# A change to a kernel

A Trainium2 kernel in raw Bass. Each change is traced through the code before it is run; then its result is given, and at the end why.

## The inputs

From the reference program:

~~~python
kernel_name = 'mk_macaron_d2_jaxref_r8_700f4f'
~~~

The reference program's inputs, by name, type and shape:

~~~text
L0_attn_x: float32 [4, 1024, 128]
L0_attn_weight: float32 [2048, 128]
L0_ffn_router_w: float32 [128, 64]
L0_ffn_shared_gate_w: float32 [128, 64]
L0_ffn_shared_up_w: float32 [128, 64]
L0_ffn_shared_down_w: float32 [64, 128]
L0_ffn_expert_gate_k: float32 [64, 128, 64]
L0_ffn_expert_up_k: float32 [64, 128, 64]
L0_ffn_expert_down_k: float32 [64, 64, 128]
L1_attn_Wq: float32 [128, 128]
L1_attn_Wk: float32 [128, 128]
L1_attn_Wv: float32 [128, 128]
L1_attn_gate_W: float32 [128, 128]
L1_attn_gate_b: float32 [128]
L1_attn_p_W: float32 [128, 128]
L1_attn_p_b: float32 [128]
L1_attn_clock_W: float32 [128, 1]
L1_attn_clock_b: float32 [1]
L1_attn_out_W: float32 [128, 128]
L1_attn_out_b: float32 [128]
L1_attn_ln1_g: float32 [128]
L1_attn_ln1_b: float32 [128]
L1_attn_ln2_g: float32 [128]
L1_attn_ln2_b: float32 [128]
L1_attn_mlp_W1: float32 [128, 512]
L1_attn_mlp_b1: float32 [512]
L1_attn_mlp_W2: float32 [512, 128]
L1_attn_mlp_b2: float32 [128]
L1_ffn_wf: float32 [128, 128]
L1_ffn_uf: float32 [128, 128]
L1_ffn_bf: float32 [128]
L1_ffn_wi: float32 [128, 128]
L1_ffn_ui: float32 [128, 128]
L1_ffn_bi: float32 [128]
L1_ffn_wc: float32 [128, 128]
L1_ffn_uc: float32 [128, 128]
L1_ffn_bc: float32 [128]
L1_ffn_wo: float32 [128, 128]
L1_ffn_uo: float32 [128, 128]
L1_ffn_bo: float32 [128]
L1_ffn_in_c: float32 [128]
~~~

## The kernel

This version passes the check below. Parts that the changes do not touch are left out, as marked.

~~~python
import math
from contextlib import ExitStack
import concourse.bass as bass
from concourse import mybir
from concourse.alu_op_type import AluOpType as ALU
F32 = mybir.dt.float32
F32R = mybir.dt.float32r
ACT = mybir.ActivationFunctionType
ds = bass.ds
P = 128
BATCH, T = 4, 1024
TOKENS = BATCH * T
BANK = 512
CHUNKS = TOKENS // BANK
HALVES = T // BANK
EPS = 1e-5
EXPERTS, HIDDEN, TOP = 64, 64, 8
PAIRS = EXPERTS * HIDDEN // P
GROUP = 4
GROUPS = PAIRS // GROUP
COLS = GROUP * P
PARTS = 3
LAG = 3
BODIES = CHUNKS // 2
HEADS, HEAD = 16, 8
TILES = T // P
def sb_in(ctx, nc):
    def sb(name, shape, dt=F32):
        return ctx.enter_context(nc.sbuf_tensor(name, shape, dt))
    return sb
def sems_in(ctx, nc, tag):
    handles = []
    def sem(name):
        handles.append(nc.alloc_semaphore(name=f"{tag}_{name}"))
        return handles[-1]
# ... lines 36 to 40 left out
def after(eng, sem, count):
    if isinstance(count, int) and count <= 0:
        return
    eng.wait_ge(sem, count)
# ... lines 45 to 47 left out
def f(ap):
    return ap.bitcast(F32)
# ... lines 50 to 52 left out
def product(pe, out, w, x, first=True, last=True):
    (w_hi, w_lo), (x_hi, x_lo) = w, x
    pe.matmul(out, w_lo, x_hi, start=first, stop=False, skip_group_check=True)
    pe.matmul(out, w_hi, x_lo, start=False, stop=False, skip_group_check=True)
    return pe.matmul(out, w_hi, x_hi, start=False, stop=last, skip_group_check=True)
def load_constants(nc, loads, exact):
    with ExitStack() as ctx:
        sem = sems_in(ctx, nc, "constants")
# ... lines 61 to 80 left out
    sb = sb_in(ctx, nc)
# ... lines 82 to 85 left out
class Norm:
    CENTERED, VARIANCE = 0, 4
    CENTERS, VARIANCES = 4, 2
    RING, SCALES = 4, 3
    VECTOR_LOWS = (0, 2, 5, 7)
    def __init__(self, sb, sem, tag, psum, consts, x, n_hi, n_lo, affine=None, keep=None,
                 splits=(), late_splits=(), raws=None, loads=(), copies=None, copied=None, x_dram=None):
        self.early, splits = len(splits), [*splits, *late_splits]
        self.psum, self.consts, self.x, self.n_hi, self.n_lo = psum, consts, x, n_hi, n_lo
        self.affine, self.keep, self.splits, self.loads = affine, keep, splits, loads
        self.copies, self.copied, self.x_dram = copies, copied, x_dram
# ... lines 97 to 102 left out
        self.log_ready, self.scale_ready, self.scaled_ready = sem("norm_log"), sem("norm_scale"), sem("norm_scaled")
# ... lines 104 to 111 left out
        self.logs_taken = self.log_ready if keep is None else self.both_log_ready
        self.raws = raws or [sb(f"{tag}_raw{i}", [P, hi.shape[1]])[:, :] for i, (_, hi, _) in enumerate(splits)]
        self.raw_loaded = [sem(f"norm_raw_loaded{i}") for i in range(len(splits))]
        self.tiles_loaded, self.split_high, self.split_low = (
            sem("norm_tiles_loaded"), sem("norm_split_high"), sem("norm_split_low"))
        self.x_loaded = [sem(f"norm_x_loaded{c}") for c in range(CHUNKS if x_dram is not None else 0)]
    def chunk(self, c):
        return slice(c * BANK, (c + 1) * BANK)
    def wait_low(self, eng, c):
        who = "vector" if c in self.VECTOR_LOWS else "pool"
        eng.wait_ge(self.low_ready[who], sum((i in self.VECTOR_LOWS) == (c in self.VECTOR_LOWS) for i in range(c + 1)))
    def wait_weights(self, eng, count=None):
        eng.wait_ge(self.split_low, self.early if count is None else count)
    def wait_banks(self, eng):
        eng.wait_ge(self.scaled_ready, CHUNKS)
        eng.wait_ge(self.logs_taken, CHUNKS)
    def take_low(self, eng, who, c):
        eng.wait_ge(self.high_ready, c + 1)
        eng.tensor_tensor(self.n_lo[:, self.chunk(c)], self.normal[:, c % self.RING, :], f(self.n_hi[:, self.chunk(c)]),
                          ALU.subtract).then_inc(self.low_ready[who], 1)
    def sync(self, sp):
        for c, arrived in enumerate(self.x_loaded):
            sp.dma_start(self.x[:, self.chunk(c)], self.x_dram[:, self.chunk(c)]).then_inc(arrived, 16)
        for raw, (source, _, _), arrived in zip(self.raws, self.splits, self.raw_loaded):
# ... lines 136 to 138 left out
        if self.copies is not None:
            for c in range(CHUNKS):
                self.wait_low(sp, c)
                for to, part in self.copies:
                    sp.dma_start(to[:, self.chunk(c)], f((self.n_hi, self.n_lo)[part][:, self.chunk(c)])
# ... lines 144 to 150 stand in the diff
            after(pe, self.scaled_ready, c - self.CENTERS + 1)
            pe.matmul(self.psum[:, self.CENTERED + c % self.CENTERS, :], self.consts["center"], self.x[:, self.chunk(c)],
                      start=True, stop=True).then_inc(self.difference_ready, 1)
        def variance(c):
            pe.wait_ge(self.squares_ready, c + 1)
            after(pe, self.logs_taken, c - self.VARIANCES + 1)
            pe.matmul(self.psum[:, self.VARIANCE + c % self.VARIANCES, :], self.consts["inv"], self.squares[:, c % 3, :],
                      start=True, stop=True).then_inc(self.variance_ready, 1)
        for c in range(CHUNKS + 1):
            if c < CHUNKS:
# ... lines 161 to 167 stand in the diff
            act.activation(self.squares[:, c % 3, :], self.psum[:, self.CENTERED + c % self.CENTERS, :],
                           ACT.Square).then_inc(self.squares_ready, 1)
        def take_logs(c):
            variance = self.psum[:, self.VARIANCE + c % self.VARIANCES, :]
            act.wait_ge(self.variance_ready, c + 1)
            act.activation(self.logs[:, c % 2, :], variance, ACT.Ln, bias=self.consts["eps"]).then_inc(self.log_ready, 1)
            if self.keep is not None:
                act.activation(self.both_logs[:, c % 2, :], variance, ACT.Ln, scale=1.0 + EPS,
                               bias=self.consts["columns"]["eps_squared"]).then_inc(self.both_log_ready, 1)
        def take_scales(c):
            after(act, self.scaled_ready, c - self.SCALES + 1)
            act.wait_ge(self.log_ready, c + 1)
# ... lines 180 to 186 left out
        for c in range(CHUNKS + 2):
            if c < CHUNKS:
                square(c)
            if c >= 2:
# ... lines 191 to 197 stand in the diff
            if c >= self.RING:
                self.wait_low(dve, c - self.RING)
# ... lines 200 to 211 left out
        for c in range(CHUNKS + 1):
            if c < CHUNKS:
                scaled(c)
# ... lines 215 to 223 stand in the diff
            pool.tensor_copy(hi, raw).then_inc(self.split_high, 1)
            pool.wait_ge(self.split_high, i + 1)
            pool.tensor_tensor(lo, raw, f(hi), ALU.subtract).then_inc(self.split_low, 1)
        for i in range(self.early):
            split(i)
# ... lines 229 to 234 stand in the diff
    with ExitStack() as ctx:
        norm = Norm(sb_in(ctx, nc), sems_in(ctx, nc, tag), tag, *args, **kinds)
        with nc.Block() as block:
            @block.sync
            def _(sp):
                norm.sync(sp)
            @block.tensor
            def _(pe):
                norm.tensor(pe)
            @block.scalar
            def _(act):
                norm.scalar(act)
            @block.vector
            def _(dve):
                norm.vector(dve)
            @block.gpsimd
            def _(pool):
                norm.gpsimd(pool)
def route_and_share(nc, tag, psum, consts, router, weights, n_hi, n_lo, mask_dram, x, spread_body, mixture):
    identity = consts["identity"]
    gate, up, down = weights
    with ExitStack() as ctx:
        sb, sem = sb_in(ctx, nc), sems_in(ctx, nc, tag)
        norm, experts = mixture(sb, sem)
# ... lines 259 to 269 left out
        hi = sb(f"{tag}_hi", [P, 2, BANK], F32R)
        lo = sb(f"{tag}_lo", [P, 2, BANK], F32R)
        logits_ready, affinity_ready, turned, best_found = sem("logits"), sem("affinity"), sem("turned"), sem("best")
# ... lines 273 to 279 left out
        LOGITS, MASK, TURNED, GATE, UP = 0, 1, 2, 4, 6
# ... lines 281 to 283 left out
        with nc.Block() as block:
            @block.sync
            def _(sp):
# ... lines 287 to 298 left out
                for stored in mask_stored:
                    sp.wait_ge(stored, 16 * CHUNKS // MASKS)
                experts.sync(sp)
            @block.tensor
            def _(pe):
# ... lines 304 to 307 left out
                def turn_affinity(c, j):
                    pe.wait_ge(affinity_ready, c + 1)
                    for q in range(4):
                        turn = pe.transpose(psum[:, TURNED + j, q * P:(q + 1) * P],
                                            affinity[:, j, q * P:(q + 1) * P], identity)
                    turn.then_inc(turned, 1)
                def down_product(c, j):
                    pe.wait_ge(low_ready, c + 1)
                    product(pe, psum[:, DOWN + j, :], down, (hi[:, j, :], lo[:, j, :])).then_inc(down_ready, 1)
# ... lines 317 to 320 left out
                def step(c, j, last):
                    if not last:
                        logits(c + 1, 1 - j)
                    if c > 0:
                        shared(c, j)
                    if not last:
                        turn_affinity(c + 1, 1 - j)
                    if last:
                        norm.wait_weights(pe, norm.early + PARTS)
                        experts.unit_products(pe, 0, 0, 0, 0, 0)
                    if c > 0:
                        down_product(c - 1, 1 - j)
                    after(pe, mask_ready, c)
                    wait_apart(pe, routed_ready, c + 1, pe_passed)
                    for q in range(4):
                        turn = pe.transpose(psum[0:EXPERTS, MASK, q * P:(q + 1) * P], routed[:, j, q, :], identity)
                    turn.then_inc(routed_turned, 1)
# ... lines 338 to 351 left out
            def _(act):
# ... lines 353 to 360 left out
                def step(c, j, last):
                    if not last:
                        affinities(c + 1, 1 - j)
                    if c > 0:
                        copy_mask(c - 1, 1 - j)
                    act.wait_ge(up_ready, c + 1)
                    after(act, silu_ready, c - 1)
                    act.activation(share[:, j, :], psum[:, GATE + j, :], ACT.Sigmoid).then_inc(share_ready, 1)
                    if last:
                        copy_mask(c, j)
                    act.wait_ge(hidden_ready, c + 1)
                    after(act, down_ready, c - 1)
                    act.copy(hi[:, j, :], hidden[:, j, :]).then_inc(high_ready, 1)
# ... lines 374 to 380 left out
            def _(dve):
# ... lines 382 to 408 left out
                def step(c, j, last):
                    pick(c, j)
                    if not (isinstance(c, int) and c == 0):
                        leave(c - 1, 1 - j)
                    dve.wait_ge(share_ready, c + 1)
                    dve.scalar_tensor_tensor(out=silu[:, j, :], in0=share[:, j, :], scalar=0.25,
                                             in1=psum[:, GATE + j, :], op0=ALU.mult,
                                             op1=ALU.mult).then_inc(silu_ready, 1)
                    dve.wait_ge(silu_ready, c + 1)
                    after(dve, low_ready, c - 1)
                    dve.tensor_tensor(hidden[:, j, :], silu[:, j, :], psum[:, UP + j, :],
                                      ALU.mult).then_inc(hidden_ready, 1)
# ... lines 421 to 427 left out
            def _(pool):
                def step(c, j, last):
                    pool.wait_ge(high_ready, c + 1)
                    pool.tensor_tensor(lo[:, j, :], hidden[:, j, :], f(hi[:, j, :]), ALU.subtract).then_inc(low_ready, 1)
# ... lines 432 to 435 left out
class Experts:
# ... lines 437 to 439 left out
        self.psum, self.weights, self.raw, self.w, self.n, self.x = psum, weights, raw, w, n, x
        self.spread, self.spread_loaded, self.spread_body = spread, spread_loaded, spread_body
        self.hi, self.lo, self.hidden, self.weighted = (tiles[name] for name in ("hi", "lo", "hidden", "weighted"))
# ... lines 443 to 455 left out
    def sync(self, sp):
        def load_weights(group, m):
            after(sp, self.low_split, PARTS * (group - 1))
            at = group % GROUPS * COLS
# ... lines 460 to 466 left out
    def unit_products(self, pe, group, pair, j, p, n):
        (w_hi, w_lo), (n_hi, n_lo), side = self.w, self.n, group % 2
        tokens = slice((2 * pair + j) * BANK, (2 * pair + j + 1) * BANK)
        cols = slice(p * P, (p + 1) * P)
        after(pe, self.hidden_ready, n - 1)
        for part, bank in ((0, self.GATE), (1, self.UP)):
# ... lines 473 to 475 left out
    def tensor(self, pe, done):
        units = list(self.units())
        w_hi, w_lo = self.w
        def down(m):
            group, pair, j, p = units[m]
            side, cols = group % 2, slice(p * P, (p + 1) * P)
# ... lines 482 to 484 left out
            product(pe, self.psum[:, self.DOWN + j, :], (w_hi[:, side, 2, cols], w_lo[:, side, 2, cols]),
                    (self.hi[:, p, :], self.lo[:, p, :]), first=p == 0, last=p == GROUP - 1).then_inc(self.down_done, 1)
# ... lines 487 to 496 left out
    def scalar(self, act):
        def high(n):
            act.wait_ge(self.hidden_ready, n + 1)
            after(act, self.down_done, n - (GROUP - 1))
            act.copy(self.hi[:, n % GROUP, :], self.hidden[:, n % 2, :]).then_inc(self.high_ready, 1)
        for n, (group, pair, j, p) in enumerate(self.units()):
            gate = self.psum[:, self.GATE + p % 2, :]
            act.wait_ge(self.up_ready, n + 1)
            act.activation(gate, gate, ACT.Silu).then_inc(self.silu_ready, 1)
            if n > 0:
                high(n - 1)
        high(GROUPS * self.PER - 1)
    def vector(self, dve, first_units_done):
# ... lines 510 to 514 left out
        w_hi = self.w[0]
# ... lines 516 to 537 left out
        add(GROUPS * CHUNKS)
        dve.wait_ge(self.added, GROUPS * CHUNKS)
    def gpsimd(self, pool):
        w_hi, w_lo = self.w
        for n, (group, pair, j, p) in enumerate(self.units()):
            pool.wait_ge(self.high_ready, n + 1)
            pool.tensor_tensor(self.lo[:, p, :], self.hidden[:, p % 2, :], f(self.hi[:, p, :]),
                               ALU.subtract).then_inc(self.low_ready, 1)
            if p == 0 and j == 1 and pair > 0 and group + 1 < GROUPS:
                pool.wait_ge(self.high_split, group * PARTS + pair)
                side = 1 - group % 2
                pool.tensor_tensor(w_lo[:, side, pair - 1, :], self.raw[:, side, pair - 1, :],
                                   f(w_hi[:, side, pair - 1, :]), ALU.subtract).then_inc(self.low_split, 1)
def moe_layer(nc, tag, psum, consts, dram, x, x_dram=None):
    with ExitStack() as ctx:
        sb = sb_in(ctx, nc)
        n_hi, n_lo = sb(f"{tag}_n_hi", [P, TOKENS], F32R), sb(f"{tag}_n_lo", [P, TOKENS], F32R)
        mask_dram = nc.dram_tensor(f"{tag}_mask", (EXPERTS, TOKENS), F32, kind="Internal").ap()
        w_hi = sb(f"{tag}_w_hi", [P, 2, PARTS, COLS], F32R)
        w_lo = sb(f"{tag}_w_lo", [P, 2, PARTS, COLS], F32R)
        spread = sb(f"{tag}_spread", [P, 2, GROUP, 2 * BANK])
        sem = sems_in(ctx, nc, f"{tag}_spread")
        spread_loaded = [sem("loaded_even"), sem("loaded_odd")]
        by_expert = mask_dram.rearrange("(g p i) t -> i g p t", i=2, p=GROUP)
        def spread_body(eng, body):
            group, tokens = body // BODIES, slice(body % BODIES * 2 * BANK, (body % BODIES + 1) * 2 * BANK)
# ... lines 564 to 567 left out
        with ExitStack() as small:
            names = ("router", "shared_gate", "shared_up", "shared_down")
            parts, splits = matrices(nc, small, tag, dram, names)
            first_group = [(dram[name][:, 0:COLS], w_hi[:, 0, m, :], w_lo[:, 0, m, :])
                           for m, name in enumerate(("gate", "up", "down"))]
            def mixture(sb, sem):
                raw = sb(f"{tag}_raw", [P, 2, PARTS, COLS])
                raws = [sb(f"{tag}_raw_{name}", [P, P])[:, :] for name in names] + [raw[:, 0, m, :] for m in range(PARTS)]
                with ExitStack() as scratch:
                    norm = Norm(sb_in(scratch, nc), sem, f"{tag}_norm", psum, consts, x, n_hi[:, :], n_lo[:, :],
                                splits=splits, late_splits=first_group, raws=raws, x_dram=x_dram)
                tiles = {"lo": sb(f"{tag}_e_lo", [P, GROUP, BANK], F32R), "weighted": sb(f"{tag}_weighted", [P, 2, BANK]),
                         "hidden": sb(f"{tag}_e_hidden", [P, 2, BANK]), "hi": sb(f"{tag}_e_hi", [P, GROUP, BANK], F32R)}
                return norm, Experts(sem, psum, [dram[name] for name in ("gate", "up", "down")], raw, tiles,
                                     (w_hi, w_lo), (n_hi, n_lo), x, spread, spread_loaded, spread_body)
            route_and_share(nc, f"{tag}_route", psum, consts, parts["router"], [parts[name] for name in names[1:]],
                            n_hi, n_lo, mask_dram, x, spread_body, mixture)
def head_attention(nc, tag, psum, consts, dram, x):
# ... lines 586 to 601 stand in the diff
        e = sb(f"{tag}_e", [P, 4, T])
        sums = sb(f"{tag}_sums", [P, 2, TILES])
        inverse = sb(f"{tag}_inverse", [P, 2, 32])
        inverse_rows = sb(f"{tag}_inverse_rows", [P, 2, 32])
        scale = sb(f"{tag}_scale", [P, 2, T])
# ... lines 607 to 614 stand in the diff
        cleared = sem("cleared")
        scale_loaded = [sem("scale_even"), sem("scale_odd")]
        out_done, scaled_ready, u_high, u_low = sem("out"), sem("scaled"), sem("u_high"), sem("u_low")
        sum_done, added = sem("sum_done"), sem("added")
        HEAD_LOADS = 8
# ... lines 620 to 629 stand in the diff
            if h % HEADS == 0:
                eng.wait_ge(copied[h // HEADS], BATCH_COPIED)
            for i, order in enumerate(orders):
                for g in range(4):
                    row = 32 * g + i * 2 * HEAD
                    eng.dma_start(f(tile[row:row + 2 * HEAD, h % 2, :]),
                                  parts_dram[dims, order:order + 2, at]).then_inc(loaded[h % 2], 16)
# ... lines 637 to 648 stand in the diff
                        sp.dma_start(inverse_dram[h % 2, :].rearrange("(s b i) -> b s i", b=P // 32, i=32)[b],
                                     inverse_rows[b * 32:b * 32 + TILES, h % 2, :]).then_inc(inverse_stored, 16)
                    sp.wait_ge(inverse_stored, 16 * (P // 32) * (h + 1))
                    after(sp, scaled_ready, (h - 1) * HALVES)
                    sp.dma_start(scale[:, h % 2, :], inverse_dram[h % 2:h % 2 + 1, :].to_broadcast([P, T])
# ... lines 654 to 669 stand in the diff
                        last = product(pe, psum[:, SUM + half, :], (w_hi[:, cols], w_lo[:, cols]),
                                       (u_hi[:, g % 2, half, :], u_lo[:, g % 2, half, :]),
                                       first=g % HEADS == 0, last=g % HEADS == HEADS - 1)
                    last.then_inc(sum_done, 1)
                def scores(h, s):
                    if s == 0:
                        pe.wait_ge(left_loaded[h % 2], 16 * HEAD_LOADS * (h // 2 + 1))
                        pe.wait_ge(right_loaded[h % 2], 16 * HEAD_LOADS * (h // 2 + 1))
                    after(pe, exp_done, h * TILES + s)
                    for tile in (s, s + 1):
                        for half in range(HALVES):
                            g = 2 * (tile % 2) + half
                            rows = slice(32 * g, 32 * (g + 1))
                            last = pe.matmul(psum[:, SCORES + g, :], left[rows, h % 2, tile * P:(tile + 1) * P],
                                             right[rows, h % 2, half * BANK:(half + 1) * BANK], start=True, stop=True)
                        last.then_inc(scores_done, 1)
                def weighted_rows(h, s):
                    pe.wait_ge(low, (h * TILES + s) // 2 + 1)
                    at_v = slice(h // HEADS * T + s * P, h // HEADS * T + (s + 1) * P)
                    for half in range(HALVES):
                        at = slice(half * BANK, (half + 1) * BANK)
                        if s == 0:
                            after(pe, scaled_ready, (h - 1) * HALVES + half + 1)
# ... lines 693 to 714 stand in the diff
                    add_head(g)
            @block.scalar
            def _(act):
                def u_highs(g):
                    after(act, sum_done, g - 1)
# ... lines 720 to 728 stand in the diff
                    after(act, low, n // 2 - 1)
                    wide = psum[:, SCORES + 2 * (s % 2):SCORES + 2 * (s % 2) + 2, :].rearrange("p a b -> p (a b)")
                    act.activation(e[:, s % 4, :], wide, ACT.Exp, scale=HEAD ** -0.5,
                                   accum_out=sums[:, h % 2, s:s + 1]).then_inc(exp_done, 1)
# ... lines 733 to 740 stand in the diff
                u_highs(COUNT - 1)
            @block.vector
            def _(dve):
                def invert(g):
                    dve.wait_ge(exp_done, (g + 1) * TILES)
                    dve.reciprocal(inverse[:, g % 2, 0:TILES], sums[:, g % 2, :]).then_inc(divided, 1)
# ... lines 747 to 749 left out
                def scale_sums(g):
                    dve.wait_ge(scale_loaded[g % 2], 16 * (g // 2 + 1))
                    dve.wait_ge(out_done, (g + 1) * TILES)
# ... lines 753 to 756 left out
                def u_lows(g):
                    for half in range(HALVES):
                        dve.wait_ge(u_high, g * HALVES + half + 1)
                        dve.tensor_tensor(u_lo[:, g % 2, half, :], u[:, half, :], f(u_hi[:, g % 2, half, :]),
                                          ALU.subtract).then_inc(u_low, 1)
                def add_batch(b):
                    dve.wait_ge(sum_done, (b + 1) * HEADS)
# ... lines 764 to 780 stand in the diff
                    dve.wait_ge(dve_high, n // 2 + 1)
                    dve.wait_ge(act_high, n // 2 + 1)
                    dve.tensor_tensor(e_lo[:, s:s + 2, :], e[:, s % 4:s % 4 + 2, :], f(e_hi[:, s:s + 2, :]),
                                      ALU.subtract).then_inc(low, 1)
                    if s == TILES - 2:
                        invert(h)
                    if s == TILES - 2 and h >= 1:
                        u_lows(h - 1)
                    if s == 2 and h > HEADS and h % HEADS == 2:
                        add_batch(h // HEADS - 1)
                scale_sums(COUNT - 1)
                u_lows(COUNT - 1)
                add_batch(BATCH - 1)
                dve.wait_ge(added, BATCH * HALVES)
def recurrent_layer(nc, tag, psum, consts, dram, x, out=None):
    columns = consts["columns"]
    with ExitStack() as ctx:
        sb, sem = sb_in(ctx, nc), sems_in(ctx, nc, tag)
        n_hi, n_lo = sb(f"{tag}_n_hi", [P, TOKENS], F32R), sb(f"{tag}_n_lo", [P, TOKENS], F32R)
        w, splits = matrices(nc, ctx, tag, dram, ("wf", "uf", "wi", "ui", "wc", "uc", "wo", "uo"))
        norm = Norm(sb, sem, f"{tag}_norm", psum, consts, x, n_hi[:, :], n_lo[:, :], splits=splits)
# ... lines 802 to 813 left out
        OUTS = (2, 3, 6, 7, 4, 5)
        with nc.Block() as block:
            @block.sync
            def _(sp):
                norm.sync(sp)
                if out is not None:
                    for n in range(BATCH * HALVES):
                        at = slice(n * BANK, (n + 1) * BANK)
                        sp.wait_ge(added, n + 1)
                        sp.dma_start(out[:, at], x[:, at]).then_inc(stored, 16)
                    sp.wait_ge(stored, 16 * BATCH * HALVES)
            @block.tensor
            def _(pe):
                GATES = (("wf", "uf"), ("wi", "ui"), ("wc", "uc"))
                def from_input(t):
                    for half in range(HALVES):
                        at = ds(t * T + half * BANK, BANK)
# ... lines 831 to 834 left out
                def from_cell(t):
                    for half in range(HALVES):
                        pe.wait_ge(low_ready, t * HALVES + half + 1)
                        for gate, (_, un) in enumerate(GATES):
                            product(pe, psum[:, SUMS[half][gate], :], w[un], (c_hi[:, half, :], c_lo[:, half, :]),
                                    first=False).then_inc(sums_ready, 1)
# ... lines 841 to 848 left out
                def output_from_input(n):
                    at, bank = slice(n * BANK, (n + 1) * BANK), OUTS[n % len(OUTS)]
                    for half in range(HALVES):
                        if bank in SUMS[half]:
                            pe.wait_ge(gates_ready, (BATCH - 1) * (3 * HALVES) + half * 3 + SUMS[half].index(bank) + 1)
# ... lines 854 to 858 left out
                for n in range(BATCH * HALVES):
                    half = n % HALVES
                    if n < HALVES:
                        pe.wait_ge(low_ready, BATCH * HALVES + half + 1)
                    product(pe, psum[:, OUTS[n % len(OUTS)], :], w["uo"], (c_hi[:, half, :], c_lo[:, half, :]),
                            first=False).then_inc(out_ready, 1)
# ... lines 865 to 867 left out
            def _(act):
                norm.scalar(act)
                for t in range(0, BATCH):
# ... lines 871 to 875 left out
                    for half in range(HALVES):
                        act.wait_ge(cell_ready, t * HALVES + HALVES + half + 1)
                        act.wait_ge(start_high, HALVES)
                        act.copy(c_hi[:, half, :], cell[:, half, :]).then_inc(high_ready, 1)
# ... lines 880 to 884 left out
            def _(dve):
# ... lines 886 to 906 left out
                for n in range(BATCH * HALVES):
                    at = slice(n * BANK, (n + 1) * BANK)
# ... lines 909 to 915 left out
def decayed_attention(nc, tag, psum, consts, w, tables, xn, residual):
    columns, inv, causal, unit_matrix, ones = (consts[name] for name in ("columns", "inv", "causal", "unit", "ones"))
    (n_hi, n_lo), (cosines, sines) = xn, tables
    with ExitStack() as ctx:
        sb, sem = sb_in(ctx, nc), sems_in(ctx, nc, tag)
# ... lines 921 to 925 left out
        q, k = ([sb(f"{tag}_{name}_{part}", [P, 2, T], F32R) for part in ("hi", "lo")] for name in "qk")
        v_hi, v_lo = (sb(f"{tag}_v_{part}", [P, T], F32R) for part in ("hi", "lo"))
        RING = 4
        e = sb(f"{tag}_e", [P, RING, BANK])
        e_hi, e_lo = (sb(f"{tag}_e_{part}", [P, RING, BANK], F32R) for part in ("hi", "lo"))
# ... lines 931 to 938 left out
        abs_ready, exp_ready, log_ready, greatest_ready = sem("abs"), sem("exp"), sem("log"), sem("greatest")
# ... lines 940 to 949 left out
        v_high, v_low = sem("v_high"), sem("v_low")
# ... lines 951 to 957 left out
        SCORES, OUT, SUMS, ONE, OTHER = 0, 2, 3, 4, 6
        UNITS = [(half, s) for half in range(HALVES) for s in range((half + 1) * (TILES // HALVES))]
        COUNT = len(UNITS)
# ... lines 961 to 971 left out
        def take_low(eng, who, n):
            at = slice(first_of(n % COUNT), BANK)
# ... lines 974 to 976 left out
        def wait_low(eng, n):
            if n >= 0:
                who = "vector" if by_vector(n) else "pool"
                eng.wait_ge(e_low[who], sum(by_vector(i) == by_vector(n) for i in range(n + 1)))
# ... lines 981 to 984 left out
        with nc.Block() as block:
# ... lines 986 to 996 left out
            def _(pe):
                def project(b, name, base):
                    for half in range(HALVES):
                        at = slice(b * T + half * BANK, b * T + (half + 1) * BANK)
# ... lines 1001 to 1084 left out
                def step(a, b, slot):
                    if a is not None and slot < COUNT:
                        scores(a, slot)
                    if b is not None:
                        prepare(b, slot)
                    if a is not None and slot >= LATE:
                        weighted_values(a, slot - LATE)
                    if b is not None and slot == SLOTS - 1:
                        pe.wait_ge(floor_ready, b + 1)
                        values(b)
                        if b + 1 < BATCH:
                            gate(b + 1)
# ... lines 1097 to 1187 left out
                def step(a, b, slot):
                    if a is not None and slot == 0:
                        if a > 0:
                            take_sums(a - 1, 1)
                        value_highs(a)
                    if a is not None and slot == ENDS[0] + LATE + 1:
                        take_sums(a, 0)
                    if a is not None and slot < COUNT:
                        weights(a, slot)
                    if a is not None and slot == 1 and a > 0:
                        invert(a - 1, 1)
                    if a is not None and slot == ENDS[0] + LATE + 2:
                        invert(a, 0)
                    if b is not None:
                        prepare(b, slot)
# ... lines 1203 to 1315 left out
                def step(a, b, slot):
                    if a is not None and slot == 0:
                        if a > 0:
                            take_values(a - 1, 1)
                        value_lows(a)
                    if a is not None and slot == ENDS[0] + LATE + 1:
                        take_values(a, 0)
                    if b is not None:
                        prepare(b, slot)
                    if a is not None and slot == 2 and a > 0:
                        leave(a - 1, 1)
                    if a is not None and slot == ENDS[0] + LATE + 3:
                        leave(a, 0)
                    if a == BATCH - 1 and slot < COUNT and by_vector(a * COUNT + slot):
                        take_low(dve, "vector", a * COUNT + slot)
# ... lines 1331 to 1340 left out
                def step(a, b, slot):
                    if a is not None and slot < COUNT and not by_vector(a * COUNT + slot):
                        take_low(pool, "pool", a * COUNT + slot)
                    if b is not None and slot == 6:
                        sum_rotated(b, "q")
                    if b is not None and slot == 7:
                        pool.wait_ge(keys_ready, b + 1)
                        pool.wait_ge(gain_ready, b + 1)
                        pool.tensor_tensor(log, log, gain, ALU.mult).then_inc(key_factor, 1)
                    if b is not None and slot == 10:
                        sum_rotated(b, "k")
# ... lines 1352 to 1357 left out
        sb, sem = sb_in(ctx, nc), sems_in(ctx, nc, tag)
        norm = Norm(sb, sem, f"{tag}_norm", psum, consts, residual, h_hi[:, :], h_lo[:, :],
                    affine=(columns["ln2_g"], columns["ln2_b"]), splits=splits)
# ... lines 1361 to 1382 left out
                def step(c, j, last):
                    if not last:
                        up(c + 1, 1 - j)
                    pe.wait_ge(gelu_ready, c * W + W)
                    for m in range(W):
                        cols = slice(m * P, (m + 1) * P)
                        pe.wait_ge(low_ready, c * W + (m + 1))
                        product(pe, bank(j, 0), (w["w2"][0][:, cols], w["w2"][1][:, cols]),
                                (g_hi[:, j, m, :], g_lo[:, j, m, :]), first=m == 0, last=m == W - 1).then_inc(down_ready, 1)
# ... lines 1392 to 1399 left out
                def step(c, j, last):
                    for m in range(W):
                        act.wait_ge(up_ready, c * W + (m + 1))
                        after(act, low_ready, (c - 2) * W + (m + 1))
                        after(act, down_ready, (c - 2) * W + (m + 1))
                        act.activation(g[:, j, m, :], bank(j, m), ACT.Gelu,
                                       bias=columns[f"b1_{m}"]).then_inc(gelu_ready, 1)
                        act.wait_ge(gelu_ready, c * W + (m + 1))
                        act.copy(g_hi[:, j, m, :], g[:, j, m, :]).then_inc(high_ready, 1)
# ... lines 1409 to 1419 left out
                def step(c, j, last):
                    if not (isinstance(c, int) and c == 0):
                        leave(c - 1, 1 - j)
                    for m in range(W):
                        dve.wait_ge(high_ready, c * W + (m + 1))
                        dve.tensor_tensor(g_lo[:, j, m, :], g[:, j, m, :], f(g_hi[:, j, m, :]), ALU.subtract).then_inc(low_ready, 1)
# ... lines 1426 to 1434 left out
        sem = sems_in(ctx, nc, tag)
# ... lines 1436 to 1450 left out
        sb = sb_in(ctx, nc)
# ... lines 1452 to 1454 left out
            n_hi, n_lo = (sb(f"{tag}_n_{part}", [P, TOKENS], F32R) for part in ("hi", "lo"))
# ... lines 1456 to 1469 left out
        w, splits = matrices(nc, ctx, f"{tag}_mlp_w", dram, ("w1", "w2"))
# ... lines 1471 to 1475 left out
        sb = sb_in(ctx, nc)
        psum = ctx.enter_context(nc.psum_tensor("psum", [P, 8, BANK], F32))
        x = sb("x", [P, TOKENS])
        center = sb("center", [P, P])
        inv, identity, eps = sb("inv", [P, P]), sb("identity", [P, P]), sb("eps", [P, 1])
# ... lines 1481 to 1486 left out
        consts = {"center": center[:, :], "inv": inv[:, :], "identity": identity[:, :], "eps": eps[:, :],
                  "causal": causal[:, :], "ones": ones[:, :], "unit": unit[:, :],
                  "columns": {name: vectors[:, i:i + 1] for i, name in enumerate(VECTORS)}}
# ... lines 1490 to 1555 left out
    dram = {name: nc.dram_tensor(f"in_{name}", a.shape, F32, kind="ExternalInput").ap() for name, a in arrays.items()}
# ... lines 1557 to 1560 left out
~~~

## The check

Each version is built for the chip and then run in the instruction-level simulator with its race detector on. The run must end, and the outputs must be finite and agree with the reference within bounds. A version can fail by a data race, a semaphore race, a deadlock, NaN or inf, wrong values, a read of memory that it has not written, or a refusal by the build. The simulator fills memory that was never written with NaN and refuses most reads of bytes that still belong to an earlier tile. The race detector takes semaphore waits and drains, with what follows from them, as order. Queue order serves between TensorE's matmuls and transposes, except in the row-tile case below; on another engine it does not order a compute instruction's write after an earlier compute instruction's read, whatever the distance. It also counts as data races, when nothing orders them, two engines on one PSUM bank and 32-partition quadrant, reads included; two matmuls from different row tiles of one tiling mode into one bank and quadrant; and two Pool instructions in which different Q7 cores both read or both write the same 16 partitions, the cores being counted from each operand's start partition. A wait on an engine's compute instruction covers its earlier compute instructions. Most reads of SBUF or PSUM bytes last written under another tensor's name are refused, padding included.

## Change 1, to the kernel above

~~~diff
--- before.py
+++ after.py
@@ -144,7 +144,7 @@
                                  ).then_inc(self.copied[c // HALVES], 16)
         if self.loads:
             sp.wait_ge(self.tiles_loaded, 16 * len(self.loads))
-    def tensor(self, pe):
+    def tensor(self, pe, beside=lambda c: None):
         def difference(c):
             if self.x_loaded:
                 pe.wait_ge(self.x_loaded[c], 16)
@@ -161,7 +161,8 @@
                 difference(c)
             if c >= 1:
                 variance(c - 1)
-    def scalar(self, act):
+            beside(c)
+    def scalar(self, act, beside=lambda c: None):
         def square(c):
             act.wait_ge(self.difference_ready, c + 1)
             after(act, self.variance_ready, c - 2)
@@ -191,7 +192,8 @@
                 take_scales(c - 2)
             if 1 <= c <= CHUNKS:
                 take_logs(c - 1)
-    def vector(self, dve):
+            beside(c)
+    def vector(self, dve, beside=lambda c: None):
         def scaled(c):
             to, centered = self.normal[:, c % self.RING, :], self.psum[:, self.CENTERED + c % self.CENTERS, :]
             scale = self.scales[:, c % self.SCALES, :]
@@ -215,9 +217,10 @@
                 high(c)
             if c - 1 in self.VECTOR_LOWS:
                 self.take_low(dve, "vector", c - 1)
+            beside(c)
         if self.keep is not None:
             dve.wait_ge(self.kept_ready, CHUNKS)
-    def gpsimd(self, pool):
+    def gpsimd(self, pool, beside=lambda c: None):
         def split(i):
             raw, (_, hi, lo) = self.raws[i], self.splits[i]
             pool.wait_ge(self.raw_loaded[i], 16)
@@ -229,6 +232,7 @@
         for c in range(CHUNKS):
             if c not in self.VECTOR_LOWS:
                 self.take_low(pool, "pool", c)
+            beside(c)
         for i in range(self.early, len(self.splits)):
             split(i)
 def layernorm(nc, tag, *args, **kinds):
@@ -586,16 +590,15 @@
     with ExitStack() as ctx:
         sb, sem = sb_in(ctx, nc), sems_in(ctx, nc, tag)
         w_hi, w_lo = sb(f"{tag}_w_hi", [P, HEADS * P], F32R), sb(f"{tag}_w_lo", [P, HEADS * P], F32R)
+        with ExitStack() as first:
+            row_hi, row_lo = (sb_in(first, nc)(f"{tag}_row_{part}", [P, TOKENS], F32R) for part in ("hi", "lo"))
+            norm = Norm(sb_in(first, nc), sem, f"{tag}_norm", psum, consts, x, row_hi[:, :], row_lo[:, :])
         e_hi, e_lo = sb(f"{tag}_e_hi", [P, TILES, T], F32R), sb(f"{tag}_e_lo", [P, TILES, T], F32R)
-        row_hi = e_hi[:, 0:BATCH, :].rearrange("p a b -> p (a b)")
-        row_lo = e_lo[:, 0:BATCH, :].rearrange("p a b -> p (a b)")
         parts_dram = nc.dram_tensor(f"{tag}_parts", (P, 3, TOKENS), F32, kind="Internal").ap()
         inverse_dram = nc.dram_tensor(f"{tag}_inverse_copy", (2, T), F32, kind="Internal").ap()
         copied = [sem(f"copied{b}") for b in range(BATCH)]
-        BATCH_COPIED = 16 * 3 * HALVES
-        layernorm(nc, f"{tag}_norm", psum, consts, x, row_hi, row_lo,
-                  splits=[(dram["head_w"], w_hi[:, :], w_lo[:, :])], copies=[(parts_dram[:, 0, :], 0), (parts_dram[:, 1, :], 1), (parts_dram[:, 2, :], 0)],
-                  copied=copied)
+        BATCH_COPIED = 16 * 3
+        w_raw = sb(f"{tag}_w_raw", [P, P])
         left = sb(f"{tag}_left", [P, 2, T], F32R)
         right = sb(f"{tag}_right", [P, 2, T], F32R)
         v_hi, v_lo = sb(f"{tag}_v_hi", [P, TOKENS], F32R), sb(f"{tag}_v_lo", [P, TOKENS], F32R)
@@ -607,8 +610,10 @@
         u = sb(f"{tag}_u", [P, HALVES, BANK])
         u_hi, u_lo = sb(f"{tag}_u_hi", [P, 2, HALVES, BANK], F32R), sb(f"{tag}_u_lo", [P, 2, HALVES, BANK], F32R)
         SCORES, OUT, SUM = 0, 4, 6
+        TURNED_HIGH, TURNED_LOW, BEHIND = 6, 7, 4
         left_loaded, right_loaded = ([sem(f"{side}_{parity}") for parity in ("even", "odd")] for side in ("left", "right"))
-        turned, v_by_act, v_by_dve = sem("turned"), sem("v_by_act"), sem("v_by_dve")
+        high_turned, low_turned, v_high, v_low = sem("high_turned"), sem("low_turned"), sem("v_high"), sem("v_low")
+        w_loaded, w_high, w_low = sem("w_loaded"), sem("w_high"), sem("w_low")
         scores_done, exp_done, dve_high, act_high, low = (
             sem("scores"), sem("exp"), sem("dve_high"), sem("act_high"), sem("low"))
         divided, inverse_ready, inverse_stored = sem("divided"), sem("inverse"), sem("inverse_stored")
@@ -620,10 +625,13 @@
         ACT_HIGH = (1, 3, 5, 7)
         TRAIL = 6
         COUNT = BATCH * HEADS
-        VALUE_BANKS = TOKENS // BANK
-        def turned_value(k):
-            part = (v_hi, v_lo)[k // VALUE_BANKS]
-            return part[:, k % VALUE_BANKS * BANK:(k % VALUE_BANKS + 1) * BANK]
+        def rows(c):
+            return slice(c * BANK, (c + 1) * BANK)
+        def behind(step):
+            def beside(c):
+                if 0 <= c - BEHIND < CHUNKS:
+                    step(c - BEHIND)
+            return beside
         def load_head(eng, tile, orders, h, loaded):
             at = slice(h // HEADS * T, (h // HEADS + 1) * T)
             dims = slice(h % HEADS * HEAD, (h % HEADS + 1) * HEAD)
@@ -637,12 +645,25 @@
         with nc.Block() as block:
             @block.sync
             def _(sp):
+                def copy_rows(b):
+                    at = slice(b * T, (b + 1) * T)
+                    for c in range(b * HALVES, (b + 1) * HALVES):
+                        norm.wait_low(sp, c)
+                    for place, part in enumerate((row_hi, row_lo, row_hi)):
+                        sp.dma_start(parts_dram[:, place, at], f(part[:, at])).then_inc(copied[b], 16)
+                copy_rows(0)
+                copy_rows(1)
                 load_head(sp, right, (0, 1), 0, right_loaded)
+                copy_rows(2)
+                copy_rows(3)
                 load_head(sp, right, (0, 1), 1, right_loaded)
                 for h in range(COUNT):
                     if h + 2 < COUNT:
                         sp.wait_ge(scores_done, (h + 1) * TILES)
                         load_head(sp, right, (0, 1), h + 2, right_loaded)
+                    if h < HEADS:
+                        after(sp, w_low, h)
+                        sp.dma_start(w_raw[:, :], dram["head_w"][:, h * P:(h + 1) * P]).then_inc(w_loaded, 16)
                     sp.wait_ge(inverse_ready, h + 1)
                     after(sp, scale_loaded[h % 2], 16 * (h // 2))
                     for b in range(P // 32):
@@ -654,16 +675,28 @@
                                  ).then_inc(scale_loaded[h % 2], 16)
             @block.gpsimd
             def _(pool):
-                load_head(pool, left, (0, 0), 0, left_loaded)
-                load_head(pool, left, (0, 0), 1, left_loaded)
+                def first_loads(c):
+                    if c in (4, 6):
+                        load_head(pool, left, (0, 0), (c - 4) // 2, left_loaded)
+                def split_weights(g):
+                    cols = slice(g * P, (g + 1) * P)
+                    pool.wait_ge(w_loaded, 16 * (g + 1))
+                    pool.tensor_copy(w_hi[:, cols], w_raw[:, :]).then_inc(w_high, 1)
+                    pool.wait_ge(w_high, g + 1)
+                    pool.tensor_tensor(w_lo[:, cols], w_raw[:, :], f(w_hi[:, cols]), ALU.subtract).then_inc(w_low, 1)
+                norm.gpsimd(pool, first_loads)
                 for h in range(2, COUNT):
                     pool.wait_ge(scores_done, (h - 1) * TILES)
                     load_head(pool, left, (0, 0), h, left_loaded)
+                    if h - 2 < HEADS:
+                        split_weights(h - 2)
             @block.tensor
             def _(pe):
                 def add_head(g):
                     cols = slice(g % HEADS * P, (g % HEADS + 1) * P)
                     pe.wait_ge(u_low, (g + 1) * HALVES)
+                    if g < HEADS:
+                        pe.wait_ge(w_low, g + 1)
                     if g % HEADS == 0:
                         after(pe, added, g // HEADS * HALVES)
                     for half in range(HALVES):
@@ -693,22 +726,28 @@
                         last = product(pe, psum[:, OUT + half, :], (v_hi[:, at_v], v_lo[:, at_v]),
                                        (e_hi[:, s, at], e_lo[:, s, at]), first=s == 0, last=s == TILES - 1)
                     last.then_inc(out_done, 1)
-                for k in range(2 * VALUE_BANKS):
-                    if k >= 8:
-                        pe.wait_ge((v_by_act, v_by_dve)[k % 2], (k - 8) // 2 + 1)
-                    for q in range(BANK // P):
-                        at = slice(k % VALUE_BANKS * BANK + q * P, k % VALUE_BANKS * BANK + (q + 1) * P)
-                        last = pe.transpose(psum[:, k % 8, q * P:(q + 1) * P],
-                                            f((row_hi, row_lo)[k // VALUE_BANKS][:, at]), consts["identity"])
-                    last.then_inc(turned, 1)
-                pe.wait_ge(v_by_act, VALUE_BANKS)
-                pe.wait_ge(v_by_dve, VALUE_BANKS)
+                def turn(c):
+                    norm.wait_low(pe, c)
+                    for bank, part, copied_out, done in ((TURNED_HIGH, row_hi, v_high, high_turned),
+                                                         (TURNED_LOW, row_lo, v_low, low_turned)):
+                        after(pe, copied_out, c)
+                        for q in range(BANK // P):
+                            at = slice(c * BANK + q * P, c * BANK + (q + 1) * P)
+                            last = pe.transpose(psum[:, bank, q * P:(q + 1) * P], f(part[:, at]), consts["identity"])
+                        last.then_inc(done, 1)
+                norm.tensor(pe, behind(turn))
+                for c in range(CHUNKS - BEHIND + 1, CHUNKS):
+                    turn(c)
+                norm.wait_banks(pe)
                 for n in range(0, COUNT * TILES + TRAIL, 2):
                     if n < COUNT * TILES:
                         scores(n // TILES, n % TILES)
                     if n >= TRAIL:
                         if n % TILES == TRAIL and n // TILES >= 2:
                             add_head(n // TILES - 2)
+                        if n == TRAIL:
+                            pe.wait_ge(v_high, CHUNKS)
+                            pe.wait_ge(v_low, CHUNKS)
                         for m in (n - TRAIL, n - TRAIL + 1):
                             weighted_rows(m // TILES, m % TILES)
                 for g in (COUNT - 2, COUNT - 1):
@@ -720,9 +759,12 @@
                     for half in range(HALVES):
                         act.wait_ge(scaled_ready, g * HALVES + half + 1)
                         act.copy(u_hi[:, g % 2, half, :], u[:, half, :]).then_inc(u_high, 1)
-                for k in range(0, 2 * VALUE_BANKS, 2):
-                    act.wait_ge(turned, k + 1)
-                    act.copy(turned_value(k), psum[:, k % 8, :]).then_inc(v_by_act, 1)
+                def take_low_rows(c):
+                    act.wait_ge(low_turned, c + 1)
+                    act.copy(v_lo[:, rows(c)], psum[:, TURNED_LOW, :]).then_inc(v_low, 1)
+                norm.scalar(act, lambda c: behind(take_low_rows)(c - 1))
+                for c in range(CHUNKS - BEHIND + 1, CHUNKS):
+                    take_low_rows(c)
                 for n in range(COUNT * TILES):
                     h, s = n // TILES, n % TILES
                     act.wait_ge(scores_done, n + 1)
@@ -733,8 +775,8 @@
                     if s in ACT_HIGH:
                         act.wait_ge(exp_done, n + 1)
                         after(act, out_done, n - (TILES - 1))
-                        if n < BATCH:
-                            act.wait_ge(copied[n], BATCH_COPIED)
+                        if n < TILES:
+                            act.wait_ge(copied[n % BATCH], BATCH_COPIED)
                         act.copy(e_hi[:, s, :], e[:, s % 4, :]).then_inc(act_high, 1)
                     if s == TILES - 1 and h >= 1:
                         u_highs(h - 1)
@@ -764,17 +806,23 @@
                     for half in range(HALVES):
                         at = slice(b * T + half * BANK, b * T + (half + 1) * BANK)
                         dve.tensor_tensor(x[:, at], x[:, at], psum[:, SUM + half, :], ALU.add).then_inc(added, 1)
+                def take_high_rows(c):
+                    dve.wait_ge(high_turned, c + 1)
+                    dve.tensor_copy(v_hi[:, rows(c)], psum[:, TURNED_HIGH, :]).then_inc(v_high, 1)
                 dve.memset(inverse[:, :, :], 0.0).then_inc(cleared, 1)
                 dve.wait_ge(cleared, 1)
-                for k in range(1, 2 * VALUE_BANKS, 2):
-                    dve.wait_ge(turned, k + 1)
-                    dve.tensor_copy(turned_value(k), psum[:, k % 8, :]).then_inc(v_by_dve, 1)
+                norm.vector(dve, lambda c: behind(take_high_rows)(c + 1))
+                for c in range(CHUNKS - BEHIND + 2, CHUNKS):
+                    take_high_rows(c)
+                for c in range(CHUNKS - 2, CHUNKS):
+                    norm.wait_low(dve, c)
+                dve.wait_ge(norm.log_ready, CHUNKS)
                 for n in range(0, COUNT * TILES, 2):
                     h, s = n // TILES, n % TILES
                     dve.wait_ge(exp_done, n + 1)
                     after(dve, out_done, n - (TILES - 1))
-                    if n < BATCH:
-                        dve.wait_ge(copied[n], BATCH_COPIED)
+                    if n < TILES:
+                        dve.wait_ge(copied[n % BATCH], BATCH_COPIED)
                     dve.tensor_copy(e_hi[:, s, :], e[:, s % 4, :]).then_inc(dve_high, 1)
                     if s == 4 and h >= 1:
                         scale_sums(h - 1)
~~~

### Trace

1. The diff, hunk by hunk.
- `Norm.tensor/scalar/vector/gpsimd` gain `beside`, called once per trip.
- In `head_attention`, `row_hi`, `row_lo` and the Norm tensors are allocated in a stack that closes before `e_hi`/`e_lo`. `BATCH_COPIED` becomes 48 and `w_raw` is new.
- New semaphores are `high_turned`, `low_turned`, `v_high`, `v_low`, `w_loaded`, `w_high`, `w_low`. Turned rows use banks 6 and 7.
- SP copies rows per batch and loads `w_raw` per head. Pool runs the norm, two early head loads and `split_weights`.
- PE interleaves `turn` with the norm, then calls `wait_banks`. `add_head` waits on `w_low`, and n == TRAIL waits on `v_high`/`v_low`.
- ACT and DVE interleave the copies out. Their `copied` waits now cover n < TILES. DVE gains closing waits.

2. Memory overlay. `row_hi` and `row_lo` are 16 KiB each. `e_hi` is 8*1024*4 = 32 KiB. Slots 0..3 of `e_hi` lie on `row_hi` batches 0..3 and slots 4..7 on `row_lo` batches 0..3. The Norm rings that the indexing shows are normal 4, squares 3, logs 2 and scales 3 banks of 2 KiB, 24 KiB in all, under the 32 KiB of `e_lo`. Their declarations are left out. On these sizes `inverse`, memset before the norm, does not lie on Norm scratch, nor do `left`, `right` or `v_hi`. Growth against the old layout is `w_raw`, 512 bytes, and the old 8 KiB raw is gone. The large tensors come to about 189 KiB against roughly 208 usable.

3. Does a write of `e_hi` overtake a reader of the rows? DVE at n=0,2,4,6 waits `copied[0],[2],[0],[2]`. ACT at s=1,3,5,7 waits `copied[1],[3],[1],[3]`. Each `copied[b]` gets three DMAs, 48, equal to `BATCH_COPIED`, and only full counts are waited on. The copies follow `norm.wait_low` for both chunks, so the `take_low` reads of `n_hi` and writes of `n_lo` are finished too. The PE transposes also read the rows. They precede `scores` in the PE queue, and both writers hold `exp_done`, which follows `scores_done`. All readers are covered.

4. Does a DVE write of `e_lo` overtake Norm scratch?
- normal: Pool's last read is chunk 6 and DVE's is chunk 7, and both are waited with `norm.wait_low(dve, c)`. The read that makes the high part is covered by `high_ready` inside `take_low`.
- squares: PE's variance(7) precedes the scores in PE order, hence `exp_done`.
- logs: `dve.wait_ge(norm.log_ready, CHUNKS)` covers the writes. ACT's reads precede the scales that the DVE scaling consumes.
- scales: DVE reads them. Its own queue would not order a later write, but `norm.wait_banks(pe)` waits `scaled_ready` 8, then scores, then `exp_done` back at DVE.
Nothing remains unordered here.

5. Coverage of trips. PE `behind(turn)` runs c=4..8, giving 0..4, then `range(5, 8)`. ACT passes c-1 over ten trips: c=5..9 gives 0..4, then 5..7. DVE passes c+1 over nine trips: c=3..8 gives 0..5, then `range(6, 8)` gives 6 and 7. Each chunk appears once on each engine.

6. Can the interleaving deadlock? The first turn is at PE c=4, after difference(4) (scaled 1) and variance(3) (squares 4, logs 2). turn(0) needs low 0, made by DVE at c=1, and no bank wait. DVE at c=3 runs scaled(3), which needs take_scales(3), at ACT c=5 behind square(5). That needs difference(5), at PE c=5 ahead of turn(1). Then DVE takes row 0, which releases the high bank for turn(1). ACT's low row 0 at c=5 sits behind take_logs(4), which needs variance(4), also ahead of turn(1). No cycle.

7. Middle trip, PE c=6. difference(6) and variance(5) precede turn(2), which needs `v_high` 2. DVE row 1 comes at c=4 after scaled(4), whose scale comes at ACT c=6 behind square(6), and difference(6) is already issued. ACT row 1 at c=6 needs `low_turned` 2 from turn(1). Low 2 is DVE's at c=3. This advances.

8. Last trips. At PE c=8, turn(4) needs `v_high` 4, row 3 at DVE c=6, whose scaled(6) needs ACT c=8. ACT c=8 needs variance(7), which PE issued first. Its row 3 needs turn(3), already done. DVE c=7 uses scale 7 from ACT c=9, then row 4. DVE c=8 takes low 7, then row 5 from turn(5). turn(5) needs `v_high` 5 (row 4) and low 5 (DVE c=6). turn(7) needs low 7, already issued. The chain drains.

9. PSUM. Norm uses 0..5; turns use 6 and 7. `after(pe, copied_out, c)` separates each turn from the previous reader, DVE on 6 and ACT on 7. Scores reuse 0..3 after `wait_banks`; ACT's square reads precede the variance, log and scale chain before `scaled_ready`. OUT on 4,5 follows `log_ready` 8. SUM on 6,7 starts at head 2, after the n == TRAIL waits for both copies. Those waits also stand before the first `weighted_rows` read of `v_hi`/`v_lo`.

10. Pool early loads. At c=4 `load_head` waits `copied[0]` = 48. That needs lows 0 and 1; Pool did 1 already, and SP's `copy_rows(0)` is its first work. `copy_rows(1)` needs 2 (DVE) and 3 (Pool c=3). Head 1 at c=6 needs no further wait, since head 0 of that batch waited in the same queue. SP's right loads come after `copy_rows(0)`. No wait points back at Pool's lows 4 or 6 except `copy_rows(2)` and `(3)`, and Pool passes both.

11. Head weights. SP at h waits `w_low` h, then writes `w_raw`. Pool g waits `w_loaded` 16(g+1), copies, waits `w_high` g+1, then subtracts with `w_low`. So both reads of `w_raw` end before its next write. First trip: SP h=0 needs scores 8, and Pool h=2 also needs scores 8. Middle: Pool h=10 splits g=8, loaded by SP at h=8, which needs inverse 8 from head 7, and PE has no wait on split 8 until head 10, n%8 = 6. Last: h=17 splits g=15, and SP loads h=15. PE in head 17 reads w 15 after `w_low` 16. Later batches reuse finished weights.

12. Legality. Pool touches only SBUF. DVE and ACT copy fp32 PSUM into F32R SBUF rows. The transposes are fp32 through `f(part)`. `norm.sync` is not called, but with no splits, `loads`, `copies` or `x_dram` it has nothing to issue. The unseen Norm lines are not guessed at.

13. Forecast. The riskiest new accesses are the writes of `e_hi`/`e_lo` over rows and Norm scratch. They are closed by `copied[n % BATCH]`, `norm.wait_low(dve, c)`, `norm.log_ready` and `wait_banks`. No fault is found in the printed lines, so the version is expected to pass; the hidden scratch declarations are the remaining doubt.

Verdict before the run: it passes the check (chance of passing: 84 in 100).

### Result

The version passed the check. It also gave the right result on a Trainium2 chip.

## Why change 1 passed

A near version deadlocked:

~~~text
DeadlockException: Deadlock detected!
simulate(): machine quiescent with 29 timeline(s) still parked — deadlock:
  core 0 I-15443: parked on SemWait { wait: SyncWait { sync_type: semaphore, id: 100, ant_name: Some("heads_norm_difference"), wait_mode: sem_ge_imm, wait_value: Some(7), wait_reg: None }, receive_overhead_ns: 4 }
  core 0 I-18124: parked on SemWait { wait: SyncWait { sync_type: semaphore, id: 104, ant_name: Some("heads_norm_scale"), wait_mode: sem_ge_imm, wait_value: Some(5), wait_reg: None }, receive_overhead_ns: 7 }
[cut]
~~~

From that version to this one:

~~~diff
--- before.py
+++ after.py
@@ -812,6 +812,6 @@
                 dve.memset(inverse[:, :, :], 0.0).then_inc(cleared, 1)
                 dve.wait_ge(cleared, 1)
-                norm.vector(dve, behind(take_high_rows))
-                for c in range(CHUNKS - BEHIND + 1, CHUNKS):
+                norm.vector(dve, lambda c: behind(take_high_rows)(c + 1))
+                for c in range(CHUNKS - BEHIND + 2, CHUNKS):
                     take_high_rows(c)
                 for c in range(CHUNKS - 2, CHUNKS):
~~~

The tightest point is the credit loop between `turn`, the norm and the row copies.

On TensorE, `turn(1)` runs in `beside(5)`, ahead of `difference(6)`. It waits by `after(pe, copied_out, c)` for `v_high` 1, which is row 0 leaving bank `TURNED_HIGH`. VectorE queues that copy among its `scaled` calls. `take_scales(4)` stands behind `square(6)` in ScalarE's trip 6, and `square(6)` needs `difference(6)`. So row 0 must be taken before `scaled(4)`.

`norm.vector(dve, lambda c: behind(take_high_rows)(c + 1))` takes it at c = 3, after `scaled(3)`. That needs only scale 4, from ScalarE's trip 5. Its `difference(5)` is issued before `turn(1)`, and every later row has at least this one-trip margin.

The near version passed `behind(take_high_rows)` itself, so row 0 came at c = 4, behind `scaled(4)`. The two printed waits fit: `heads_norm_scale` at 5 is likely VectorE in `scaled(4)`, and `heads_norm_difference` at 7 is ScalarE in `square(6)`. TensorE would then be parked in `turn(1)` on `v_high`, in the part that is cut.

The deciding rule comes from the code: each engine's stream is in order, so no wait may depend on something queued behind it around the loop. The printed part of the message fits it.

The trace in hindsight. The forecast was right. Steps 6 to 8 decided it: they place row 0 at VectorE c = 3 after `scaled(3)`, and `difference(5)` and `difference(6)` ahead of the turns that need them. The two printed waits of the near version fit this very loop. Step 10 is false in one sentence: `copy_rows(2)` and `copy_rows(3)` are not the only waits on Pool's lows 4 and 6. `turn(4)` and `turn(6)` wait for them on TensorE by `norm.wait_low(pe, c)`, and VectorE's closing `norm.wait_low(dve, c)` waits for low 6. The verdict is unharmed, since Pool's early loads wait only on `copied[0]`, which needs lows 0 and 1. The trace did not remark that the margin is a single trip. Step 2 took the scratch sizes (24 KiB in all) from the ring indexing, since the declarations are left out, step 4 relied on a `scaled` body that is partly left out, and step 12 relied on `norm.sync` having nothing to issue. The pass settles these doubts for the simulator, and this version's chip run gave the right result.

To carry over. When bank turns and their copies are interleaved into an existing pipeline through per-trip hooks, trace for each engine which pipeline step stands ahead of the copy that frees the bank. Then check that no such step needs work queued behind the turn waiting for that bank.
